# A change to a kernel

A Trainium2 kernel in Tile. Each change is traced through the code before it is run; then its result is given, and at the end why.

## The inputs

From the reference program:

~~~python
kernel_name = 'mk_conv_preact_d4_conv_nchw32_c1f305'
~~~

The reference program's inputs, by name, type and shape:

~~~text
x: float32 [8, 32, 256, 256]
L0_conv_w1r: float32 [32, 32, 32, 32]
L0_conv_w1i: float32 [32, 32, 32, 32]
L0_conv_w2r: float32 [32, 32, 32, 32]
L0_conv_w2i: float32 [32, 32, 32, 32]
L0_conv_bias: float32 [1, 32, 1, 1]
L1_conv_kernel: float32 [5, 5]
L2_conv_weight_ih: float32 [96, 96]
L2_conv_bias_ih: float32 [96]
L2_conv_weight_hh: float32 [96, 32]
L2_conv_bias_hh: float32 [96]
L3_conv_W: float32 [32, 160, 1, 1]
L3_conv_b: float32 [32]
~~~

## The kernel

This version passes the check below. Parts that the changes do not touch are left out, as marked.

~~~python
from contextlib import ExitStack
import numpy as np
import concourse.bass as bass
import concourse.tile as tile
from concourse import mybir
from concourse._compat import with_exitstack
F32 = mybir.dt.float32
AF = mybir.ActivationFunctionType
ALU = mybir.AluOpType
AX = mybir.AxisListType
PSUM = bass.MemoryType.PSUM
DRAM = bass.MemoryType.DRAM
P = 128
B, C, H, W = 8, 32, 256, 256
NG = 16
KM = 32
EPS = 1e-5
BIG = 3.0e38
AFTER = mybir.DependencyInfo(mybir.DependencyClass.Sync, mybir.DependencyReason.DATA)
A = 4
Q = H // A
NT = 9
TS = 28
ORDER = tuple(8 * i + 2 * g + c for i in range(C // 8) for c in range(2) for g in range(4))
BLOCKS = (8, 0, 1, 2, 3, 4, 5, 6, 7)
class Consts:
    pass
def load_consts(tc, pool, d):
    nc = tc.nc
    k = Consts()
    for name in ("sign", "sel", "msel", "fw", "gw", "eh", "ident", "ident32", "pair", "valid", "conv"):
        t = pool.tile(list(d[name].shape), F32, name=f"c_{name}")
        nc.sync.dma_start(out=t, in_=d[name])
        setattr(k, name, t)
    k.mean = pool.tile([P, P], F32, name="c_mean")
    nc.vector.memset(k.mean, 1.0 / (2 * H * W))
    k.dc = pool.tile([P, P], F32, name="c_dc")
    nc.vector.memset(k.dc, 0.0)
    nc.vector.memset(k.dc[0:1], 1.0 / (H * W))
    k.ones = pool.tile([P, P], F32, name="c_ones")
    nc.vector.memset(k.ones, 1.0)
    k.mhalf = pool.tile([P, NG], F32, name="c_mhalf")
    nc.vector.memset(k.mhalf, -0.5)
    return k
def finish_stats(tc, pool, psum, k, mv, n, lhsT, tag, ptag="stat", pbufs=1):
    nc = tc.nc
    sq = pool.tile([P, n], F32, name=f"sq_{tag}", tag=f"sq_{tag}")
    nc.vector.tensor_tensor(sq, mv[:, :, 0], mv[:, :, 0], ALU.mult)
    nc.vector.tensor_tensor(mv[:, :, 1], mv[:, :, 1], sq, ALU.add)
    ps = psum.tile([P, n, 2], F32, name=f"stat_{tag}", tag=ptag, bufs=pbufs)
    nc.tensor.matmul(ps, lhsT=lhsT, rhs=mv, start=True, stop=True)
    st = pool.tile([P, n, 2], F32, name=f"st_{tag}", tag=f"st_{tag}")
    nc.vector.tensor_copy(st, ps)
    sq2 = pool.tile([P, n], F32, name=f"sq2_{tag}", tag=f"sq2_{tag}")
    nc.vector.tensor_tensor(sq2, st[:, :, 0], st[:, :, 0], ALU.mult)
    ve = pool.tile([P, n], F32, name=f"ve_{tag}", tag=f"ve_{tag}")
# ... lines 57 to 60 left out
def forward_and_mix(tc, k, d, smd, xmean):
    nc = tc.nc
    CH = 4
    NK = C // CH
    HB = H // 32
    KC = 4
    AHEAD = 7
    SLICES = 4
    HW = float(H * W)
    with ExitStack() as ctx:
        one = ctx.enter_context(tc.tile_pool(name="m1", bufs=1))
        wp = ctx.enter_context(tc.tile_pool(name="mw", bufs=1))
        xf = one.tile([P, 2, B, KM, KM], F32, name="xf")
        wts = {}
        def load_weights(q, wp):
            wts[q] = wp.tile([P, KM, KC, C], F32, name=f"wt_{q}", tag="wt")
            nc.sync.dma_start(out=wts[q].rearrange("p y j o -> p (y j o)"), in_=d["wm"][q])
        with ExitStack() as inner:
            fwd = inner.enter_context(tc.tile_pool(name="a1c", bufs=1))
            xp = inner.enter_context(tc.tile_pool(name="a1x", bufs=AHEAD))
            wk = inner.enter_context(tc.tile_pool(name="a1w", bufs=2))
            sm = inner.enter_context(tc.tile_pool(name="a1s", bufs=2))
            ps = inner.enter_context(tc.tile_pool(name="a1p", bufs=1, space=PSUM))
            fh = fwd.tile([P, 2, HB, P], F32, name="fh")
            nc.sync.dma_start(out=fh, in_=d["fh"])
            junk = [fwd.tile([P, 2, 2 * H], F32, name=f"junk_{i}") for i in range(2)]
            units = [(b, n) for b in range(B) for n in range(NK)]
            zero = fwd.tile([P, B], F32, name="zero")
            xs, ys, sps, squares, turned = {}, {}, {}, {}, {}
            def load(u):
                b, n = units[u]
                xs[u] = xp.tile([P, 2, CH, H], F32, name=f"xa_{u}", tag="xa")
                nc.sync.dma_start(out=xs[u].rearrange("p t c h -> p (t c h)"), in_=d["xt"][b, n])
            def over_columns(u):
                b, n = units[u]
                if n == 0:
                    ys[b] = wk.tile([P, NK, 2, HB, KM], F32, name=f"y_{b}", tag="y")
                    squares[b] = sm.tile([P, NG], F32, name=f"sq_{b}", tag="sq")
                xt = xs.pop(u)
                yp = ps.tile([P, 2, H], F32, name=f"yp_{u}", tag="yp", bufs=3)
# ... lines 101 to 119 left out
            def over_rows(b, i, lo=0, hi=NK):
                if b not in sps:
                    sps[b] = ps.tile([P, CH, 512], F32, name=f"sp_{b}", tag="sp")
# ... lines 123 to 134 left out
            def turn(b):
                sp = sps.pop(b)
                xb = wk.tile([P, KM, KM], F32, name=f"xb_{b}", tag="xb")
                nc.vector.transpose(
                    xb.rearrange("p y x -> p (y x)"),
                    sp[:, :, 0 : NK * KM].rearrange("p i (n y) -> p y n i", y=KM),
                )
                ex = sm.tile([P, 4, NG, 2], F32, name=f"ex_{b}", tag="ex")
                nc.vector.tensor_copy(ex, squares.pop(b).unsqueeze(1).unsqueeze(3).to_broadcast([P, 4, NG, 2]))
                nc.vector.tensor_copy(zero[:, b : b + 1], xb[:, 0, 0:1])
                turned[b] = xb, ex
            def statistics(b):
                xb, ex = turned[b]
                ms = ps.tile([P, 2], F32, name=f"ms_{b}", tag="st")
# ... lines 149 to 152 left out
                st = sm.tile([P, 3], F32, name=f"st_{b}", tag="st")
# ... lines 154 to 157 left out
                rs = sm.tile([P, 1], F32, name=f"rs_{b}", tag="rs")
# ... lines 159 to 161 left out
                turned[b] = xb, rs
            def normalise(b):
                xb, rs = turned.pop(b)
                xb = xb.rearrange("p y x -> p (y x)")
                nc.vector.tensor_scalar_mul(xb, xb, rs)
                nc.scalar.activation(xf[:, 0, b].rearrange("p y x -> p (y x)"), xb, AF.Copy, scale=k.sign)
                for s in range(2):
                    for ri in range(2):
                        r, r2 = 64 * s + 32 * ri, 64 * s + 32 * (1 - ri)
                        nc.gpsimd.dma_start(
                            out=xf[r : r + 32, 1, b].rearrange("p y x -> p (y x)"), in_=xb[r2 : r2 + 32]
                        )
            with tc.manual_schedule(engines=None):
# ... lines 175 to 199 left out
                by_group = fwd.tile([P, B, NG], F32, name="by_group")
# ... lines 201 to 206 left out
                xm = ps.tile([P, B, NG], F32, name="xm", tag="st")
                nc.tensor.matmul(xm, lhsT=k.ones, rhs=by_group, start=True, stop=True)
                nc.vector.tensor_copy(xmean, xm)
        wp2 = ctx.enter_context(tc.tile_pool(name="mw2", bufs=5))
        sp = ctx.enter_context(tc.tile_pool(name="ms", bufs=2))
        ps = ctx.enter_context(tc.tile_pool(name="mp", bufs=4, space=PSUM))
        NQ = KM // KC
        KY = KM // 2
        with tc.manual_schedule(engines=None):
            for q in range(1, 6):
                load_weights(q, wp2)
            for q in range(NQ):
# ... lines 219 to 221 left out
                mps = [
                    [ps.tile([P, 2 * B, 2, KY], F32, name=f"mp_{q}_{s}_{h}", tag=f"mp{s}") for h in range(2)]
# ... lines 224 to 236 left out
                for s in range(2):
                    sm = sp.tile([P, B, 2, KM], F32, name=f"sm_{q}_{s}", tag=f"sm{s}")
# ... lines 239 to 251 left out
def inverse_and_conv(tc, k, d, smd, xmean, x2d, stb):
    nc = tc.nc
    CH = 8
    G = CH // 2
    QP = Q + 2
    HW = float(H * W)
    BANKS = ((0, 2), (2, 6), (6, 9))
    PIECES = ((0, 3), (3, 6), (6, 9))
    BEFORE = ((0,), (2,), (4,), (6,), (7,), (8,), (), ())
    BEHIND = ((1,), (3,), (5,), (), (), (), (), ())
    with ExitStack() as ctx:
        one = ctx.enter_context(tc.tile_pool(name="a2c", bufs=1))
        xp = ctx.enter_context(tc.tile_pool(name="a2x", bufs=1))
        wk = ctx.enter_context(tc.tile_pool(name="a2w", bufs=2))
        sm = ctx.enter_context(tc.tile_pool(name="a2s", bufs=3))
        ps = ctx.enter_context(tc.tile_pool(name="a2p", bufs=1, space=PSUM))
        bias = one.tile([P, C], F32, name="bias0")
        nc.sync.dma_start(out=bias, in_=d["b0"].partition_broadcast(P))
        junk = one.tile([P, 16, Q], F32, name="junk")
        x1s = []
        for i in range(5):
            t = one.tile([P, NT, CH, QP], F32, name=f"x1_{i}")
# ... lines 274 to 278 left out
        def x1_of(u, ch):
            return x1s[(2 * u + ch) % 5][0]
        def pair_of(u, ch, g, lo, hi, q0=1, rows=slice(0, P)):
            return x1s[(2 * u + ch) % 5][1][rows, 2 * lo : 2 * hi, g, q0 : q0 + Q]
        def by_pair(t):
            return t.rearrange("p (k c g) -> p k c g", c=2, g=G)
        def twice(t, n):
            return t.rearrange("p (k g) -> p k g", g=G).unsqueeze(2).to_broadcast([P, n, 2, G])
        def load_spectrum(b):
            t = xp.tile([P, C, 2, KM], F32, name=f"spec_{b}", tag="spec")
            for ri in range(2):
                for ro in range(2):
                    nc.sync.dma_start(
                        out=t[64 * ri : 64 * ri + 64, :, ro], in_=smd[b, ri ^ ro].rearrange("s x o y -> (s x) o y")
                    )
            specs[b] = t
        def spectrum(b):
            t = specs[b]
            nc.vector.tensor_scalar_mul(t[64:128, :, 1], t[64:128, :, 1], -1.0)
            y0 = ps.tile([P, C], F32, name=f"y0_{b}", tag="st")
            nc.tensor.matmul(y0, lhsT=k.dc, rhs=t[:, :, 0, 0], start=True, stop=True)
            yb = sm.tile([P, C], F32, name=f"yb_{b}", tag="yb")
            nc.vector.tensor_tensor(yb, y0, bias, ALU.add)
            pairs = by_pair(yb)
            m1 = sm.tile([P, NG], F32, name=f"m1_{b}", tag="m1")
# ... lines 304 to 307 left out
            up = sm.tile([P, C], F32, name=f"dcu_{b}", tag="dcu")
# ... lines 309 to 312 left out
        def load(u, i):
            b, h = units[u]
            lo, hi = PIECES[i]
            for ch in range(2):
                t = xp.tile([P, hi - lo, CH, Q], F32, name=f"xb_{u}_{ch}_{i}", tag=f"xb{ch}{i}")
                nc.gpsimd.dma_start(
                    out=t.rearrange("p t c q -> p (t c q)"), in_=d["xl"][b, 2 * h + ch, :, lo * CH * Q : hi * CH * Q]
                )
                for p in range(lo, hi):
                    xs[u, ch, p] = t[:, p - lo]
        def begin(u):
            state[u] = dict(
                tt=wk.tile([P, A, CH, Q], F32, name=f"tt_{u}", tag="tt"),
                sq=sm.tile([P, 2, G, 2], F32, name=f"sq1_{u}", tag="sq1"),
                s1=sm.tile([P, 2, 4, 2, G], F32, name=f"s1_{u}", tag="s1"),
                r=[None, None],
            )
        def over_rows(u, c):
            b, h = units[u]
            tp = ps.tile([P, 2, H], F32, name=f"tp_{u}_{c}", tag="s")
# ... lines 333 to 342 left out
        def over_columns(u, p):
            tt = state[u]["tt"]
            ups = [ps.tile([P, CH * Q], F32, name=f"up_{u}_{p}_{ch}", tag="up", bufs=2) for ch in range(2)]
# ... lines 346 to 362 left out
        def squares(u, ch, n):
            lo, hi = ((0, 1), (1, NT))[n]
            for g in range(G):
                nc.scalar.activation(
                    junk[:, : 2 * (hi - lo)],
                    pair_of(u, ch, g, lo, hi),
                    AF.Square,
                    accum_out=state[u]["sq"][:, ch, g, n : n + 1],
                )
        def scale(u, ch):
            sq = state[u]["sq"]
            vp = ps.tile([P, G], F32, name=f"v1_{u}_{ch}", tag="st")
            for n in range(2):
                nc.tensor.matmul(vp, lhsT=k.valid[:, n, :], rhs=sq[:, ch, :, n], start=n == 0, stop=n == 1)
            ve = sm.tile([P, G], F32, name=f"ve1_{u}_{ch}", tag=f"ve1{ch}")
            nc.vector.tensor_scalar(ve, vp, 0.0, EPS, ALU.max, ALU.add)
            r = sm.tile([P, G], F32, name=f"r1_{u}_{ch}", tag=f"r1{ch}")
            nc.gpsimd.tensor_tensor(r, ve, k.mhalf[:, :G], ALU.pow)
            state[u]["r"][ch] = r
        def conv_within(u, ch, g):
            vps = []
            for lo, hi in BANKS:
                vp = ps.tile([P, 2 * (hi - lo), Q], F32, name=f"vp_{u}_{ch}_{g}_{lo}", tag="vp", bufs=4)
                nc.tensor.matmul(vp, lhsT=k.conv[:, 0:P], rhs=pair_of(u, ch, g, lo, hi), start=True, stop=False)
                vps.append(vp)
            return vps
        def conv_across(u, ch, g, vps):
            for (lo, hi), vp in zip(BANKS, vps):
                for r, o, q0 in ((slice(0, 64), slice(64, 128), 2), (slice(64, 128), slice(0, 64), 0)):
                    nc.tensor.matmul(
                        vp[o],
                        lhsT=k.conv[r, P : P + 64],
                        rhs=pair_of(u, ch, g, lo, hi, q0, r),
                        start=False,
                        stop=True,
                    )
            s1 = state[u]["s1"]
            srcs = ((0, 1, vps[0][:, 0:2]), (1, 2, vps[0][:, 2:4]), (2, 6, vps[1]), (6, 9, vps[2]))
            for n, (lo, hi, src) in enumerate(srcs):
                x = pair_of(u, ch, g, lo, hi)
                nc.vector.scalar_tensor_tensor(
                    x, src, state[u]["r"][ch][:, g : g + 1], x, ALU.mult, ALU.add, accum_out=s1[:, 0, n, ch, g : g + 1]
                )
        def squares2(u, ch, g):
            for n, (lo, hi) in enumerate(((0, 1), (1, 2), (2, 9))):
                nc.scalar.activation(
                    junk[:, : 2 * (hi - lo)],
                    pair_of(u, ch, g, lo, hi),
                    AF.Square,
                    accum_out=state[u]["s1"][:, 1, n, ch, g : g + 1],
                )
        def store(u, ch):
            b, h = units[u]
            c0 = 2 * CH * h + CH * ch
            for a in range(A):
                for p, t in enumerate(BLOCKS):
                    lo, hi = 0 if t == 0 else 2, 32 if t == NT - 1 else 30
                    nc.sync.dma_start(
                        out=x2d[b, a, c0 : c0 + CH, TS * t + lo : TS * t + hi].rearrange("c w q -> w c q"),
                        in_=x1_of(u, ch)[32 * a + lo : 32 * a + hi, p, :, 1 : 1 + Q],
                    )
        def statistics(u):
            b, h = units[u]
            s1 = state.pop(u)["s1"]
            n8 = 2 * G
            sp = ps.tile([P, 2, n8], F32, name=f"s2_{u}", tag="st")
            for kind in range(2):
                for n in range(4 - kind):
                    nc.tensor.matmul(
                        sp[:, kind],
                        lhsT=k.valid[:, 2 + min(n, 2), :],
                        rhs=s1[:, kind, n].rearrange("p c g -> p (c g)"),
                        start=n == 0,
                        stop=n == 3 - kind,
                    )
            st = sm.tile([P, 2, n8], F32, name=f"st2_{u}", tag="st2")
            nc.vector.tensor_copy(st, sp)
            ve = sm.tile([P, n8], F32, name=f"ve2_{u}", tag="ve2")
            nc.vector.tensor_tensor(ve, st[:, 0], st[:, 0], ALU.mult)
            nc.vector.tensor_tensor(ve, st[:, 1], ve, ALU.subtract)
            nc.vector.tensor_scalar(ve, ve, 0.0, EPS, ALU.max, ALU.add)
            nc.gpsimd.tensor_tensor(st[:, 1], ve, k.mhalf[:, :n8], ALU.pow)
            for kind in range(2):
                for a in range(A):
                    nc.vector.tensor_copy(
                        by_pair(stb[:, kind, b, a, 2 * CH * h : 2 * CH * (h + 1)]), twice(st[:, kind], 2)
                    )
        def transform(u, p, again):
            over_columns(u, p)
            if p == 0:
                for ch in range(2):
                    squares(u, ch, 0)
            if again < n:
                for i, (_, hi) in enumerate(PIECES):
                    if p == hi - 1:
                        load(again, i)
        n = len(units)
        with tc.manual_schedule(engines=None):
            load_spectrum(0)
            for i in range(3):
                load(0, i)
            spectrum(0)
            for u in range(2):
# ... lines 466 to 471 left out
            for ch in range(2):
                squares(0, ch, 1)
                scale(0, ch)
            for u in range(n):
                for g in range(2 * G):
# ... lines 477 to 484 left out
                    squares2(u, g // G, g % G)
                    if g == 1 and u > 0:
                        scale(u, 1)
                    if g == 2:
                        if u > 0:
                            statistics(u - 1)
                        if u % 2 == 0 and u + 2 < n:
                            spectrum(units[u + 2][0])
                    if g == G and u + 2 < n:
                        begin(u + 2)
                    if g >= G and u + 2 < n:
                        over_rows(u + 2, 2 * (g - G))
                    if g == 5 and u + 1 < n:
                        squares(u + 1, 0, 1)
                    if g == 7 and u % 2 and u + 3 < n:
                        load_spectrum(units[u + 3][0])
                    if g % G == G - 1:
                        store(u, g // G)
                if u + 1 < n:
                    scale(u + 1, 0)
                    squares(u + 1, 1, 1)
            statistics(n - 1)
def recurrence(tc, k, d, x2d, x3d, fwd, stb, mean1, mv3):
    nc = tc.nc
    WB = 8
    NB = W // WB
    NH = 4
    NC = 2
    BC = B // NC
    with ExitStack() as ctx:
        one = ctx.enter_context(tc.tile_pool(name="bc", bufs=1))
        blk = ctx.enter_context(tc.tile_pool(name="bb", bufs=2))
        wk = ctx.enter_context(tc.tile_pool(name="bw", bufs=2))
        ps = ctx.enter_context(tc.tile_pool(name="bp", bufs=1, space=PSUM))
        def rows(i):
            return slice(32 * i, 32 * i + 32)
        wih = one.tile([P, 3, 3, C], F32, name="wih")
        whh = one.tile([P, 3, C], F32, name="whh")
        wmain = one.tile([P, 3, P], F32, name="wmain")
        nc.vector.memset(wmain, 0.0)
        for i in range(A):
            nc.sync.dma_start(out=wih[rows(i)], in_=d["wihT"].rearrange("(t c) (g o) -> c t g o", t=3, g=3))
            nc.sync.dma_start(out=whh[rows(i)], in_=d["whhT"].rearrange("c (g o) -> c g o", g=3))
            for j in range(A):
                if abs(i - j) < 2 and (i, j) not in ((1, 2), (2, 1)):
                    t = i - j + 1
                    nc.sync.dma_start(
                        out=wmain[rows(i), :, rows(j)],
                        in_=d["wihT"][32 * t : 32 * t + 32].rearrange("c (g o) -> c g o", g=3),
                    )
        bih = one.tile([P, 3], F32, name="bih")
        bhh = one.tile([P, 3], F32, name="bhh")
        nc.sync.dma_start(out=bih, in_=d["bih"])
        nc.sync.dma_start(out=bhh, in_=d["bhh"])
        brz = one.tile([P, 3], F32, name="brz")
        nc.vector.tensor_tensor(brz[:, 0:2], bih[:, 0:2], bhh[:, 0:2], ALU.add)
        nc.vector.tensor_scalar_mul(brz[:, 2:3], brz[:, 1:2], -1.0)
        scp = ps.tile([P, 3, B], F32, name="scp", tag="r0")
        for kind in range(3):
            for b in range(B):
                nc.tensor.matmul(
                    scp[:, kind, b : b + 1],
                    lhsT=stb[:, kind, b].rearrange("p a c -> p (a c)"),
                    rhs=k.ident[:, 0:1],
                    start=True,
                    stop=True,
                )
        sc = one.tile([P, 3, B], F32, name="sc2")
        nc.vector.tensor_copy(sc, scp)
        nc.vector.tensor_copy(mean1, sc[:, 2])
        shift = one.tile([P, B], F32, name="shift2")
        nc.vector.scalar_tensor_tensor(shift, sc[:, 0], -1.0, sc[:, 1], ALU.mult, ALU.mult)
        hs = [[one.tile([P, BC, Q + 2], F32, name=f"hs_{x}_{i}") for i in range(NH)] for x in range(NC)]
        for t in hs[0] + hs[1]:
            nc.vector.memset(t, 0.0)
        bst = one.tile([P, B, NB, 6], F32, name="bst")
        raws, norms, psums = {}, {}, {}
        def load(bi):
            t = blk.tile([P, B, WB, Q], F32, name=f"xw_{bi}", tag="xw", bufs=4)
            nc.sync.dma_start(
                out=t.rearrange("p b w q -> p b (w q)"),
                in_=x2d[:, :, :, bi * WB : (bi + 1) * WB, :].rearrange("b a c w q -> (a c) b (w q)"),
            )
            raws[bi] = t
            norms[bi] = blk.tile([P, B, WB, Q], F32, name=f"xn_{bi}", tag="xn")
        def normalise(bi, b):
            ins = nc.scalar.activation(
                norms[bi][:, b], raws[bi][:, b], AF.Identity, bias=shift[:, b : b + 1], scale=sc[:, 1, b : b + 1]
            )
            if bi:
                tc.keep_in_program_order(ins)
        def mm(out, i, j, lhsT, rhs, start, stop):
            return nc.tensor.matmul(out[rows(j)], lhsT=lhsT, rhs=rhs[rows(i)], start=start, stop=stop)
        R, Z, N = 0, 1, 2
        GATES = ((R, "r"), (Z, "z"), (N, "ni"))
        CROSS = ((0, 3, 0, 0), (2, 2, 1, 1), (0, 1, 2, 1), (2, 0, 3, 2))
        def own(n, gate):
            w, x = divmod(n, NC)
            if w >= W:
                return
            key = ("r", "z", "nh")[gate]
            out = psums[n, key] = ps.tile([P, BC, Q], F32, name=f"{key}_{n}", tag=f"{key}{x}")
            cur = norms[w // WB][:, x * BC : (x + 1) * BC, w % WB, :]
            for i in range(A):
                mm(out, i, i, whh[rows(i), gate, :], cur, True, gate == N)
        sem = tc.alloc_semaphore("own_parts")
        sigz = {}
        def main(n, prev):
            for gate, key in GATES:
                if gate == N:
                    psums[n, key] = ps.tile([P, BC, Q], F32, name=f"ni_{n}", tag=f"ni{n % NC}")
                nc.tensor.matmul(
                    psums[n, key], lhsT=wmain[:, gate, :], rhs=prev[:, :, 1 : 1 + Q], start=gate == N, stop=False
                )
        def cross(n, prev):
            for gate, key in GATES:
                if gate == Z:
                    own(n + 1, gate)
                for t, i, j, q0 in CROSS:
                    ins = mm(psums[n, key], i, j, wih[rows(i), t, gate, :], prev[:, :, q0 : q0 + Q], False, True)
                    if (gate, i) == (R, 3):
                        if n == NC:
                            ins._wait_ge(sem, 1)
                        else:
                            tc.add_manual_dep(ins.ins, sigz.pop(n - 1).ins.name, AFTER, reason="row groups of a bank")
                if gate != Z:
                    own(n + 1, gate)
        def step(w, x):
            bi, wi = w // WB, w % WB
            bs = slice(x * BC, (x + 1) * BC)
            raw, cur = raws[bi][:, bs, wi, :], norms[bi][:, bs, wi, :]
            new = hs[x][w % NH][:, :, 1 : 1 + Q]
            if w == 0:
                nc.vector.tensor_copy(new, cur)
            else:
                n, prev = NC * w + x, hs[x][(w - 1) % NH]
                if n == NC:
                    for gate in (R, Z, N):
                        own(n, gate)
                    tc.keep_in_program_order(nc.tensor.drain().then_inc(sem, 1))
                main(n, prev)
                cross(n, prev)
                p = {g: psums.pop((NC * w + x, g)) for g in ("r", "z", "ni", "nh")}
                r = wk.tile([P, BC, Q], F32, name=f"rs_{w}_{x}", tag=f"rs{x}")
                z = wk.tile([P, BC, Q], F32, name=f"zs_{w}_{x}", tag=f"zs{x}")
                m = wk.tile([P, BC, Q], F32, name=f"n_{w}_{x}", tag=f"n{x}")
                zm = wk.tile([P, BC, Q], F32, name=f"zm_{w}_{x}", tag=f"zm{x}")
                a = wk.tile([P, BC, Q], F32, name=f"a_{w}_{x}", tag=f"a{x}")
                nc.scalar.activation(r, p["r"], AF.Sigmoid, bias=brz[:, 0:1])
                nc.vector.scalar_tensor_tensor(m, p["nh"], bhh[:, 2:3], r, ALU.add, ALU.mult)
                nc.vector.tensor_tensor(m, p["ni"], m, ALU.add)
                sigz[n] = nc.scalar.activation(z, p["z"], AF.Sigmoid, bias=brz[:, 1:2])
                nc.scalar.activation(zm, p["z"], AF.Sigmoid, bias=brz[:, 2:3], scale=-1.0)
                nc.scalar.activation(m, m, AF.Tanh, bias=bih[:, 2:3])
                nc.gpsimd.tensor_tensor(a, zm, cur, ALU.mult)
                late()
                nc.vector.tensor_tensor(m, m, z, ALU.mult)
                nc.vector.tensor_tensor(new, m, a, ALU.add)
            nc.gpsimd.tensor_tensor(raw, raw, new, ALU.add)
        pieces, tops = [], {}
        def late():
            if pieces:
                tc.keep_in_program_order(pieces.pop(0)())
        def store(bi, dst, t):
            for a in range(A):
                for b2 in range(2):
                    nc.sync.dma_start(
                        out=dst[bi, :, b2, a].rearrange("(i c) n -> c i n", c=C),
                        in_=t[rows(a), 4 * b2 : 4 * b2 + 4].rearrange("p i w q -> p i (w q)"),
                    )
        def running(bi, wi):
            def piece():
                if wi == 0:
                    tops[bi] = blk.tile([P, B, WB, Q], F32, name=f"fm_{bi}", tag="fm", bufs=3)
                t, x = tops[bi], raws[bi][:, :, wi]
                last = t[:, :, wi - 1] if wi else tops[bi - 1][:, :, WB - 1] if bi else x
                ins = nc.vector.tensor_tensor(t[:, :, wi], x, last, ALU.max)
                if wi == WB - 1:
                    store(bi, fwd, t)
                return ins
            pieces.append(piece)
        def finish(bi):
            raw = raws[bi]
            store(bi, x3d, raw)
            for b in range(B):
                pieces.append(
                    lambda b=b: nc.vector.bn_stats(bst[:, b, bi, :], raw[:, b].rearrange("p w q -> p (w q)"))
                )
        load(0)
        for b in range(B):
            normalise(0, b)
        for bi in range(NB):
            if bi + 1 < NB:
                load(bi + 1)
            for wi in range(WB):
                for x in range(NC):
                    step(bi * WB + wi, x)
                running(bi, wi)
                if bi + 1 < NB and wi < WB // 2:
                    for b in (2 * wi, 2 * wi + 1):
                        normalise(bi + 1, b)
            finish(bi)
        while pieces:
            late()
        for b in range(B):
            nc.vector.bn_aggr(mv3[:, b, :], bst[:, b])
def maxima_and_mix(tc, k, d, x3d, fwd, mv3, mean1, out):
    nc = tc.nc
    WB = 8
    NB = W // WB
    with ExitStack() as ctx:
        one = ctx.enter_context(tc.tile_pool(name="cc", bufs=1))
        blk = ctx.enter_context(tc.tile_pool(name="cb", bufs=2))
        op = ctx.enter_context(tc.tile_pool(name="co", bufs=3))
        ps = ctx.enter_context(tc.tile_pool(name="cp", bufs=2, space=PSUM))
        w3 = one.tile([P, 5, C], F32, name="w3")
        b3 = one.tile([P, 1], F32, name="b3")
        for j in range(4):
            q = slice(32 * j, 32 * j + 32)
            nc.sync.dma_start(out=w3[q], in_=d["w3T"].rearrange("(t c) o -> c t o", t=5))
            nc.sync.dma_start(out=b3[q], in_=d["b3"].unsqueeze(1))
        sta, _ = finish_stats(tc, one, ps, k, mv3, B, k.pair, "c", "o1", 2)
        st = one.tile([P, 2, 2], F32, name="st3")
        for i in range(4):
            q = slice(32 * i, 32 * i + 32)
            nc.vector.tensor_copy(st[q], sta[q, i::4, :])
        shift = one.tile([P, 2], F32, name="shift3")
        nc.vector.scalar_tensor_tensor(shift, st[:, :, 0], -1.0, st[:, :, 1], ALU.mult, ALU.mult)
        wsc = one.tile([P, 2, 5, C], F32, name="wsc")
        for b2 in range(2):
            nc.vector.tensor_scalar_mul(wsc[:, b2], w3, st[:, b2, 1:2])
            nc.vector.tensor_tensor(wsc[:, b2, 0], wsc[:, b2, 0], k.ident32, ALU.add)
        wsum = one.tile([P, A, C], F32, name="wsum")
        nc.vector.tensor_tensor(wsum[:, 0], w3[:, 0], w3[:, 1], ALU.add)
        for t in range(2, 5):
            nc.vector.tensor_tensor(wsum[:, 0], wsum[:, 0], w3[:, t], ALU.add)
        for j in range(1, A):
            nc.vector.tensor_copy(wsum[:, j], wsum[:, 0])
        sel = one.tile([P, 2, 4], F32, name="sel")
        nc.vector.memset(sel, 0.0)
        for i in range(4):
            q = slice(32 * i, 32 * i + 32)
            nc.vector.tensor_copy(sel[q, :, i], shift[q])
        bp = ps.tile([P, 2, 4], F32, name="bp", tag="o0")
        nc.tensor.matmul(
            bp.rearrange("p b i -> p (b i)"),
            lhsT=wsum.rearrange("p j o -> p (j o)"),
            rhs=sel.rearrange("p b i -> p (b i)"),
            start=True,
            stop=True,
        )
        bres = one.tile([P, 2, 4], F32, name="bres")
        nc.vector.tensor_scalar_add(bres, bp, b3[:, 0:1])
        nc.vector.tensor_tensor(bres, bres, mean1.rearrange("p (b i) -> p b i", b=2), ALU.add)
        QP = Q + 2
        cuts = one.tile([P, 2, 2 * WB, QP], F32, name="cuts")
# ... lines 741 to 744 left out
        top = one.tile([P, 2, WB, QP], F32, name="top")
        nc.vector.memset(top, -BIG)
        xs = {}
        def load(bi):
            for src, tag, bufs in ((x3d, "x3", 2), (fwd, "fw", 2)):
                t = xs[bi, tag] = blk.tile([P, 2, A, WB, Q], F32, name=f"{tag}_{bi}", tag=tag, bufs=bufs)
                nc.sync.dma_start(out=t.rearrange("p b a w q -> p b a (w q)"), in_=src[bi])
        after = None
        with tc.manual_schedule(engines=None):
            load(NB - 1)
            for bi in range(NB - 1, -1, -1):
                if bi > 0:
                    load(bi - 1)
                xt, fw = xs.pop((bi, "x3")), xs.pop((bi, "fw"))
                rev = blk.tile([P, 2, A, WB, Q], F32, name=f"rv_{bi}", tag="rv")
                if after is not None:
                    nc.vector.tensor_tensor(rev[:, :, :, WB - 1, :], after, xt[:, :, :, WB - 1, :], ALU.max)
                else:
                    nc.vector.tensor_copy(rev[:, :, :, WB - 1, :], xt[:, :, :, WB - 1, :])
                for w in range(WB - 2, -1, -1):
                    nc.vector.tensor_tensor(rev[:, :, :, w, :], rev[:, :, :, w + 1, :], xt[:, :, :, w, :], ALU.max)
                after = rev[:, :, :, 0, :]
                x = [xt[:, :, a] for a in range(A)]
                down = blk.tile([P, 3, 2, WB, Q], F32, name=f"dn_{bi}", tag="dn", bufs=1)
                up = blk.tile([P, 3, 2, WB, Q], F32, name=f"up_{bi}", tag="up", bufs=1)
                dq = blk.tile([P, 2, WB, QP], F32, name=f"dq_{bi}", tag="dq", bufs=1)
                uq = blk.tile([P, 2, WB, QP], F32, name=f"uq_{bi}", tag="uq", bufs=1)
                tt = nc.vector.tensor_tensor
                tt(down[:, 1], x[0], x[1], ALU.max)
                tt(up[:, 1], x[2], x[3], ALU.max)
                tt(top[:, :, :, 1 : 1 + Q], down[:, 1], up[:, 1], ALU.max)
                df, uf, tf = (t.rearrange("p b w q -> p (b w q)") for t in (dq, uq, top))
                nc.vector.tensor_tensor_scan(df, cutf[:, 0], tf, -BIG, ALU.min, ALU.max)
                nc.vector.tensor_tensor_scan(uf[:, ::-1], cutf[:, 1, ::-1], tf[:, ::-1], -BIG, ALU.min, ALU.max)
                before, after4 = dq[:, :, :, 0:Q], uq[:, :, :, 2 : 2 + Q]
                tt(down[:, 0], before, x[0], ALU.max)
                tt(down[:, 1], before, down[:, 1], ALU.max)
                tt(down[:, 2], down[:, 1], x[2], ALU.max)
                tt(up[:, 2], after4, x[3], ALU.max)
                tt(up[:, 1], after4, up[:, 1], ALU.max)
                tt(up[:, 0], up[:, 1], x[1], ALU.max)
                downs = [down[:, 0], down[:, 1], down[:, 2], dq[:, :, :, 1 : 1 + Q]]
                ups = [uq[:, :, :, 1 : 1 + Q], up[:, 0], up[:, 1], up[:, 2]]
                fws, rvs = [fw[:, :, a] for a in range(A)], [rev[:, :, a] for a in range(A)]
                pts = [
                    [ps.tile([P, 2 * H], F32, name=f"o_{bi}_{b2}_{i}", tag=f"o{i}") for i in range(4)] for b2 in range(2)
                ]
                def mix(b2, t, src, first=False, last=False):
                    for j in range(A):
                        for i in range(4):
                            q = slice(32 * i, 32 * i + 32)
                            nc.tensor.matmul(
                                pts[b2][i][32 * j : 32 * j + 32].rearrange("p (w q) -> p w q", q=Q),
                                lhsT=wsc[q, b2, t, :],
                                rhs=src[j][q, b2],
                                start=first,
                                stop=last,
                            )
                for t, src in ((0, x), (3, fws), (4, rvs)):
                    for b2 in range(2):
                        mix(b2, t, src, first=t == 0)
                for b2 in range(2):
                    mix(b2, 1, downs)
                    mix(b2, 2, ups, last=True)
                    ot = op.tile([P, 4, 2 * H], F32, name=f"ot_{bi}_{b2}", tag="ot")
                    for i in range(4):
                        nc.scalar.activation(ot[:, i], pts[b2][i], AF.Identity, bias=bres[:, b2, i : i + 1])
                    nc.scalar.dma_start(out=out[bi, b2], in_=ot)
@with_exitstack
def kernel_body(ctx: ExitStack, tc: tile.TileContext, d: dict, out: bass.AP):
    pool = ctx.enter_context(tc.tile_pool(name="const", bufs=1))
    dram = ctx.enter_context(tc.tile_pool(name="scratch", bufs=1, space=DRAM))
    k = load_consts(tc, pool, d)
    xmean = pool.tile([P, B, NG], F32, name="xmean")
    mean1 = pool.tile([P, B], F32, name="mean1")
    mv3 = pool.tile([P, B, 2], F32, name="mv3")
    smd = dram.tile([B, 2, 2, KM, C, KM], F32, name="smd")
    x2d = dram.tile([B, A, C, W, Q], F32, name="x2d")
    x3d = dram.tile([W // 8, P, 2, A, 8 * Q], F32, name="x3d")
    fwd = dram.tile([W // 8, P, 2, A, 8 * Q], F32, name="fwd")
    forward_and_mix(tc, k, d, smd, xmean)
    with tc.tile_pool(name="later", bufs=1) as later:
        stb = later.tile([P, 3, B, A, C], F32, name="stb")
# ... lines 828 to 830 left out
def constants():
# ... lines 832 to 834 left out
    def angle(f, t):
        return 2.0 * np.pi * (np.outer(f, t) % 256) / 256.0
    a = angle(n, ky)
    fw = np.stack([np.cos(a), -np.sin(a)], 1).reshape(2, P, 2, KM).transpose(1, 0, 2, 3)
# ... lines 839 to 842 left out
    fh = np.tile(fh.reshape(8, 32, 2, P).transpose(1, 2, 0, 3), (4, 1, 1, 1))
    sign = np.where(np.arange(P) % 64 < 32, 1.0, -1.0)[:, None]
    i = np.arange(P)
    sel = (i[:, None] < C) * (i[:, None] // 2 == np.arange(NG)) / (2.0 * H * W)
# ... lines 847 to 854 left out
    ident32 = np.tile(np.eye(C), (4, 1))
# ... lines 856 to 860 left out
    both = {"fh": fh, "fw": fw, "sign": sign, "sel": sel, "msel": msel, "gw": gw, "eh": eh, "ident": ident, "ident32": ident32, "pair": pair, "valid": valid}
# ... lines 862 to 875 left out
def arrays_of(inputs):
    a = {name: np.asarray(v) for name, v in inputs.items()}
    wc = TS * np.array(BLOCKS)[:, None] + np.arange(32)[None, :]
    order = np.array(ORDER)
# ... lines 880 to 885 left out
    laid = {
# ... lines 887 to 892 left out
        "bih": np.tile(a["L2_conv_bias_ih"][order3].reshape(3, C).T, (4, 1)),
        "whhT": a["L2_conv_weight_hh"][order3][:, order].T,
        "bhh": np.tile(a["L2_conv_bias_hh"][order3].reshape(3, C).T, (4, 1)),
# ... lines 896 to 899 left out
def kernel(**inputs):
# ... lines 901 to 904 left out
    for name, a in arrays_of(inputs).items():
        arrays[f"in_{name}_dram"] = a
        d[name] = nc.dram_tensor(
            f"in_{name}_dram", a.shape, mybir.dt.from_np(a.dtype), kind="ExternalInput"
        ).ap()
    out = nc.dram_tensor("out_0_dram", (W // 8, 2, P, 4, 2 * H), F32, kind="ExternalOutput").ap()
# ... lines 911 to 916 left out
~~~

## The check

Each version is built for the chip and then run in the instruction-level simulator with its race detector on. The run must end, and the outputs must be finite and agree with the reference within bounds. A version can fail by a data race, a semaphore race, a deadlock, NaN or inf, wrong values, a read of memory that it has not written, or a refusal by the build. The simulator fills memory that was never written with NaN and refuses most reads of bytes that still belong to an earlier tile. Tile gives a tile its slot at its first write; tiles of one tag take their slots in the order in which the code first writes them, while other ready work may be reordered; a deadlock over slots is found when the kernel is built.

## Change 1, to the kernel above

~~~diff
--- before.py
+++ after.py
@@ -518,20 +518,21 @@
         ps = ctx.enter_context(tc.tile_pool(name="bp", bufs=1, space=PSUM))
         def rows(i):
             return slice(32 * i, 32 * i + 32)
-        wih = one.tile([P, 3, 3, C], F32, name="wih")
-        whh = one.tile([P, 3, C], F32, name="whh")
-        wmain = one.tile([P, 3, P], F32, name="wmain")
-        nc.vector.memset(wmain, 0.0)
+        weights = one.tile([P, 4, 3, 2 * C], F32, name="weights")
+        nc.vector.memset(weights, 0.0)
+        def put(kind, i, j, src):
+            at = slice(32 * (j % 2), 32 * (j % 2) + 32)
+            nc.sync.dma_start(out=weights[rows(i), kind, :, at], in_=src.rearrange("c (g o) -> c g o", g=3))
+        def tap(t):
+            return d["wihT"][32 * t : 32 * t + 32]
         for i in range(A):
-            nc.sync.dma_start(out=wih[rows(i)], in_=d["wihT"].rearrange("(t c) (g o) -> c t g o", t=3, g=3))
-            nc.sync.dma_start(out=whh[rows(i)], in_=d["whhT"].rearrange("c (g o) -> c g o", g=3))
-            for j in range(A):
-                if abs(i - j) < 2 and (i, j) not in ((1, 2), (2, 1)):
-                    t = i - j + 1
-                    nc.sync.dma_start(
-                        out=wmain[rows(i), :, rows(j)],
-                        in_=d["wihT"][32 * t : 32 * t + 32].rearrange("c (g o) -> c g o", g=3),
-                    )
+            put(0, i, i, tap(1))
+            put(0, i, i ^ 1, tap(2 if i % 2 else 0))
+            put(1, i, i, d["whhT"])
+        put(2, 1, 2, tap(0))
+        put(2, 2, 1, tap(2))
+        put(3, 3, 0, tap(0))
+        put(3, 0, 3, tap(2))
         bih = one.tile([P, 3], F32, name="bih")
         bhh = one.tile([P, 3], F32, name="bhh")
         nc.sync.dma_start(out=bih, in_=d["bih"])
@@ -567,48 +568,71 @@
             )
             raws[bi] = t
             norms[bi] = blk.tile([P, B, WB, Q], F32, name=f"xn_{bi}", tag="xn")
-        def normalise(bi, b):
-            ins = nc.scalar.activation(
-                norms[bi][:, b], raws[bi][:, b], AF.Identity, bias=shift[:, b : b + 1], scale=sc[:, 1, b : b + 1]
+        def normalise(bi, b, half):
+            w = slice(half * WB // 2, (half + 1) * WB // 2)
+            nc.scalar.activation(
+                norms[bi][:, b, w], raws[bi][:, b, w], AF.Identity, bias=shift[:, b : b + 1], scale=sc[:, 1, b : b + 1]
             )
-            if bi:
-                tc.keep_in_program_order(ins)
-        def mm(out, i, j, lhsT, rhs, start, stop):
-            return nc.tensor.matmul(out[rows(j)], lhsT=lhsT, rhs=rhs[rows(i)], start=start, stop=stop)
         R, Z, N = 0, 1, 2
-        GATES = ((R, "r"), (Z, "z"), (N, "ni"))
-        CROSS = ((0, 3, 0, 0), (2, 2, 1, 1), (0, 1, 2, 1), (2, 0, 3, 2))
+        OWN, WITHIN, SAME, NEXT = 1, 0, 2, 3
+        pairs = (slice(0, 64), slice(64, 128))
+        sem, count = tc.alloc_semaphore("tiles"), [0]
+        some = [False]
+        def free(ins):
+            if some[0]:
+                tc.declare_no_dep(ins.ins, group="signals", reason="later matmuls of the same half step end last")
+        def within(out, kind, gate, src, start, stop, wait=None):
+            for i, r in enumerate(pairs):
+                ins = nc.tensor.matmul(out[r], lhsT=weights[r, kind, gate, :], rhs=src[r], start=start, stop=stop)
+                if wait and i == 0:
+                    ins._wait_ge(sem, wait)
+        def across(out, kind, gate, prev, stop, wait=None, signal=False):
+            for i, q0 in ((0, 2), (1, 0)):
+                r = pairs[i]
+                q0 = q0 if kind == NEXT else 1
+                ins = nc.tensor.matmul(
+                    out[pairs[1 - i]],
+                    lhsT=weights[r, kind, gate, :],
+                    rhs=prev[r, :, q0 : q0 + Q],
+                    start=False,
+                    stop=stop,
+                )
+                if wait and i == 0:
+                    ins._wait_ge(sem, wait)
+                if signal and i == 1:
+                    ins.then_inc(sem, 1)
+                    count[0] += 1
+                    tc.add_to_no_dep_group("signals", ins.ins)
+                    tc.no_tile_sem_insts.add(ins.ins.name)
+                    some[0] = True
         def own(n, gate):
             w, x = divmod(n, NC)
             if w >= W:
                 return
             key = ("r", "z", "nh")[gate]
-            out = psums[n, key] = ps.tile([P, BC, Q], F32, name=f"{key}_{n}", tag=f"{key}{x}")
-            cur = norms[w // WB][:, x * BC : (x + 1) * BC, w % WB, :]
-            for i in range(A):
-                mm(out, i, i, whh[rows(i), gate, :], cur, True, gate == N)
-        sem = tc.alloc_semaphore("own_parts")
-        sigz = {}
-        def main(n, prev):
-            for gate, key in GATES:
-                if gate == N:
-                    psums[n, key] = ps.tile([P, BC, Q], F32, name=f"ni_{n}", tag=f"ni{n % NC}")
-                nc.tensor.matmul(
-                    psums[n, key], lhsT=wmain[:, gate, :], rhs=prev[:, :, 1 : 1 + Q], start=gate == N, stop=False
-                )
-        def cross(n, prev):
-            for gate, key in GATES:
-                if gate == Z:
-                    own(n + 1, gate)
-                for t, i, j, q0 in CROSS:
-                    ins = mm(psums[n, key], i, j, wih[rows(i), t, gate, :], prev[:, :, q0 : q0 + Q], False, True)
-                    if (gate, i) == (R, 3):
-                        if n == NC:
-                            ins._wait_ge(sem, 1)
-                        else:
-                            tc.add_manual_dep(ins.ins, sigz.pop(n - 1).ins.name, AFTER, reason="row groups of a bank")
-                if gate != Z:
-                    own(n + 1, gate)
+            if gate == N:
+                t = psums[n, key] = ps.tile([P, 2, BC, Q], F32, name=f"nh_{n}", tag=f"nh{x}")
+                out = t[:, 0]
+            else:
+                out = psums[n, key] = ps.tile([P, BC, Q], F32, name=f"{key}_{n}", tag=f"{key}{x}")
+            within(out, OWN, gate, norms[w // WB][:, x * BC : (x + 1) * BC, w % WB, :], True, gate == N)
+        def gates(n, prev):
+            same = prev[:, :, 1 : 1 + Q]
+            r, z = psums[n, "r"], psums[n, "z"]
+            ni = psums[n, "ni"] = ps.tile([P, BC, Q], F32, name=f"ni_{n}", tag=f"ni{n % NC}")
+            within(r, WITHIN, R, same, False, False)
+            across(z, SAME, Z, prev, False, wait=count[0], signal=True)
+            first = count[0]
+            within(ni, WITHIN, N, same, True, False)
+            across(z, NEXT, Z, prev, False, signal=True)
+            own(n + 1, Z)
+            across(r, SAME, R, prev, False, wait=first, signal=True)
+            within(z, WITHIN, Z, same, False, True, wait=count[0] - 1)
+            across(r, NEXT, R, prev, True)
+            own(n + 1, R)
+            across(ni, SAME, N, prev, False)
+            own(n + 1, N)
+            across(ni, NEXT, N, prev, True)
         def step(w, x):
             bi, wi = w // WB, w % WB
             bs = slice(x * BC, (x + 1) * BC)
@@ -619,32 +643,33 @@
             else:
                 n, prev = NC * w + x, hs[x][(w - 1) % NH]
                 if n == NC:
-                    for gate in (R, Z, N):
+                    for gate in (Z, R, N):
                         own(n, gate)
-                    tc.keep_in_program_order(nc.tensor.drain().then_inc(sem, 1))
-                main(n, prev)
-                cross(n, prev)
-                p = {g: psums.pop((NC * w + x, g)) for g in ("r", "z", "ni", "nh")}
+                    nc.tensor.drain().then_inc(sem, 1)
+                    count[0] += 1
+                gates(n, prev)
+                p = {g: psums.pop((n, g)) for g in ("r", "z", "ni", "nh")}
                 r = wk.tile([P, BC, Q], F32, name=f"rs_{w}_{x}", tag=f"rs{x}")
-                z = wk.tile([P, BC, Q], F32, name=f"zs_{w}_{x}", tag=f"zs{x}")
                 m = wk.tile([P, BC, Q], F32, name=f"n_{w}_{x}", tag=f"n{x}")
                 zm = wk.tile([P, BC, Q], F32, name=f"zm_{w}_{x}", tag=f"zm{x}")
                 a = wk.tile([P, BC, Q], F32, name=f"a_{w}_{x}", tag=f"a{x}")
-                nc.scalar.activation(r, p["r"], AF.Sigmoid, bias=brz[:, 0:1])
-                nc.vector.scalar_tensor_tensor(m, p["nh"], bhh[:, 2:3], r, ALU.add, ALU.mult)
+                nh, z = p["nh"][:, 0], p["nh"][:, 1]
+                rs = nc.scalar.activation(r, p["r"], AF.Sigmoid, bias=brz[:, 0:1])
+                nhr = nc.vector.scalar_tensor_tensor(m, nh, bhh[:, 2:3], r, ALU.add, ALU.mult)
+                zms = nc.scalar.activation(zm, p["z"], AF.Sigmoid, bias=brz[:, 2:3], scale=-1.0)
+                ins = nc.scalar.activation(z, p["z"], AF.Sigmoid, bias=brz[:, 1:2])
+                tc.add_manual_dep(ins.ins, nhr.ins.name, AFTER, reason="one engine in a bank at a time")
+                for reader in (rs, zms, ins):
+                    free(reader)
                 nc.vector.tensor_tensor(m, p["ni"], m, ALU.add)
-                sigz[n] = nc.scalar.activation(z, p["z"], AF.Sigmoid, bias=brz[:, 1:2])
-                nc.scalar.activation(zm, p["z"], AF.Sigmoid, bias=brz[:, 2:3], scale=-1.0)
                 nc.scalar.activation(m, m, AF.Tanh, bias=bih[:, 2:3])
                 nc.gpsimd.tensor_tensor(a, zm, cur, ALU.mult)
-                late()
-                nc.vector.tensor_tensor(m, m, z, ALU.mult)
-                nc.vector.tensor_tensor(new, m, a, ALU.add)
+                if pieces[x]:
+                    pieces[x].pop(0)()
+                nc.vector.tensor_tensor(z, m, z, ALU.mult)
+                free(nc.vector.tensor_tensor(new, z, a, ALU.add))
             nc.gpsimd.tensor_tensor(raw, raw, new, ALU.add)
-        pieces, tops = [], {}
-        def late():
-            if pieces:
-                tc.keep_in_program_order(pieces.pop(0)())
+        pieces, tops = ([], []), {}
         def store(bi, dst, t):
             for a in range(A):
                 for b2 in range(2):
@@ -658,34 +683,37 @@
                     tops[bi] = blk.tile([P, B, WB, Q], F32, name=f"fm_{bi}", tag="fm", bufs=3)
                 t, x = tops[bi], raws[bi][:, :, wi]
                 last = t[:, :, wi - 1] if wi else tops[bi - 1][:, :, WB - 1] if bi else x
-                ins = nc.vector.tensor_tensor(t[:, :, wi], x, last, ALU.max)
+                nc.vector.tensor_tensor(t[:, :, wi], x, last, ALU.max)
                 if wi == WB - 1:
                     store(bi, fwd, t)
-                return ins
-            pieces.append(piece)
+            pieces[0].append(piece)
         def finish(bi):
             raw = raws[bi]
             store(bi, x3d, raw)
             for b in range(B):
-                pieces.append(
+                pieces[1].append(
                     lambda b=b: nc.vector.bn_stats(bst[:, b, bi, :], raw[:, b].rearrange("p w q -> p (w q)"))
                 )
-        load(0)
-        for b in range(B):
-            normalise(0, b)
-        for bi in range(NB):
-            if bi + 1 < NB:
-                load(bi + 1)
-            for wi in range(WB):
-                for x in range(NC):
-                    step(bi * WB + wi, x)
-                running(bi, wi)
-                if bi + 1 < NB and wi < WB // 2:
-                    for b in (2 * wi, 2 * wi + 1):
-                        normalise(bi + 1, b)
-            finish(bi)
-        while pieces:
-            late()
+        with tc.manual_schedule(engines=None):
+            load(0)
+            load(1)
+            for half in range(2):
+                for b in range(B):
+                    normalise(0, b, half)
+            for bi in range(NB):
+                for wi in range(WB):
+                    if wi == WB // 2 and bi + 2 < NB:
+                        load(bi + 2)
+                    for x in range(NC):
+                        step(bi * WB + wi, x)
+                        if bi + 1 < NB:
+                            half, b = divmod(NC * wi + x, B)
+                            normalise(bi + 1, b, half)
+                    running(bi, wi)
+                finish(bi)
+            tc.declare_fence(nc.tensor.drain().ins, group="signals")
+            for piece in pieces[0] + pieces[1]:
+                piece()
         for b in range(B):
             nc.vector.bn_aggr(mv3[:, b, :], bst[:, b])
 def maxima_and_mix(tc, k, d, x3d, fwd, mv3, mean1, out):
~~~

### Trace

1. The hunks in order.
   - `wih`, `whh` and `wmain` become one `weights` tile [128,4,3,64], filled by `put`.
   - `normalise` works on half blocks.
   - `mm`, `main` and `cross` become `within`, `across` and `gates`, with semaphore `tiles`, `count` and the group `signals`.
   - `nh` becomes [P,2,BC,Q], and its second half holds `z` in PSUM.
   - `step` gains a manual dependency and calls to `free`.
   - `pieces` splits into two lists.
   - The driver moves into `manual_schedule`, loads two blocks ahead and ends with a fence.

2. Space. `weights` is 4·3·64·4 = 3072 B. The old tiles were 1152 + 384 + 1536 = 3072 B. Tags `zs0` and `zs1` disappear, so SBUF shrinks. PSUM tags are r0, r1, z0, z1, nh0, nh1, ni0 and ni1. `nh` is 2·4·64·4 = 2048 B, exactly one bank, so eight banks are used. `scp` shares r0 as before.

3. Are the weights the same taps? The column block is j%2.
   - Kind 0 has i→i tap 1, 0→1 and 2→3 tap 0, 1→0 and 3→2 tap 2. The old `t = i - j + 1` gives those values.
   - `put(2,1,2,tap(0))` sits in row block 1, column block 0. `across` with i=0 writes partitions 64..127, so it lands on j=2 with q0=1, matching old (0,1,2,1).
   - `put(2,2,1,tap(2))` lands on j=1, q0=1.
   - `put(3,3,0,tap(0))` is read by i=1 with q0=0, and `put(3,0,3,tap(2))` by i=0 with q0=2. Both match `CROSS`.

   The other entries are zero from the memset, and the `hs` borders are memset to 0. The values agree.

4. Accumulation flags. Bank r: `own` starts, then WITHIN, SAME, and NEXT with stop. Bank z: `own` starts, SAME, NEXT, then WITHIN with stop. Bank ni: WITHIN starts, SAME, then NEXT stops. Each starting pair writes 0..63 and 64..127 once, and the Trainium skill's PSUM page limits the clear to the written quadrants, so the second start spares the first. The `z` half of bank nh has no matmul writes. ScalarE fills it before VectorE reads it.

5. Semaphore values. At n=2 the drain gives 1. z SAME waits 1 and its i=1 matmul makes 2, so `first` = 2. z NEXT makes 3. r SAME waits 2 and makes 4. WITHIN z waits `count[0] - 1` = 3. Step n=3 waits 4, then makes 5, 6 and 7, with waits 5 and 6. Middle trip n=256: the count on entry is 1 + 3·254 = 763, with waits 763, 764 and 765. The last trip, n=511, enters at 1528 and ends at 1531. Every increment a wait needs was issued before it. All come from TensorE, so no foreign increment can meet a wait.

6. Can different row tiles meet in one bank and quadrant? WITHIN and OWN map row half 0→0 and 1→1; SAME and NEXT map 0→1 and 1→0. Each change of mapping needs a completed predecessor.
   - z: `own(n,Z)` then z SAME(n). That waits for r SAME(n-1) i=1, issued after `own(n,Z)`. At n=2 the drain covers it.
   - r: WITHIN R then r SAME waits `first`, from z SAME, issued after WITHIN R and `own(n,R)`.
   - z: NEXT then WITHIN waits for z NEXT's own signal.
   - ni: WITHIN N precedes z NEXT, whose completion the queue awaited before reaching ni SAME.

   The TensorE page states that matmuls start and end in program order, so the last signal speaks for earlier ones. Each wait is on i=0, and i=1 is queued behind it.

7. Do the readers lose a needed order through `free`? Only three i=1 matmuls per step are in `signals`. `rs` still depends on r NEXT, later in the same bank. `zms` and `z` still depend on both WITHIN z matmuls. `new` overwrites an `hs` slot whose readers, three w-steps earlier, end with the ungrouped ni NEXT. nh and ni have no signal writes, so `nhr` and the ni add need no exemption. Later banks are rewritten by TensorE itself, after their readers. The fence on a drain covers the pool's end. How the builder handles these calls is not visible.

8. Bank nh between engines. `nhr` reads half 0 on VectorE while ScalarE could write half 1. `tc.add_manual_dep(ins.ins, nhr.ins.name, AFTER, ...)` orders the write after the read, in the argument order the passing code used. `nc.vector.tensor_tensor(z, m, z, ALU.mult)` follows ScalarE's write by data. It and the final add each have one PSUM input, and the fp32 PSUM writes are legal. `own(n+1, N)` uses the other nh bank and waits for `new(n-1)`.

9. Could program order deadlock? PE in step n waits for `new(n-1)`, which needs only PE work of step n-1. ScalarE issues r, zm, z, tanh; z waits for `nhr`, which waits for r. VectorE issues `nhr`, the ni add, a piece, the product and `new`; GpSimd's `a` needs only zm and `cur`. There is no cycle.

10. `norms` with two slots. `norms[bi+1]` is first written after `step(8bi,0)`. `norms[bi-1]` was last read in step (8bi-1,1). Index `NC*wi+x` runs 0..15, so half 0 fills at wi 0..3 and half 1 at 4..7. The last step of block bi calls `own` on w=8bi+8, in half 0. Block 0 is filled fully beforehand. Block 31 reads `norms[31]`, filled during block 30.

11. `raws` with four slots. Block 2 at wi=4 loads 4 into the slot of 0. The eight `bn_stats` of block 0 are popped in block 1's eight x=1 steps, and its last running maximum at block 1's first x=0 step. Both lie before that load in program order. Block 29 makes the last load, of 31. At the end one running piece and eight statistics remain, emitted in the final loop. `fm` with three slots closes likewise, since running pieces lag by one w.

12. Names and ends. No use of `late`, `mm`, `main` or `sigz` remains. `own(512)` returns at `w >= W`, and each step pops all four banks.

13. Weighing. No fault follows from the printed lines. The riskiest access is the freed reading of r and z past signal matmuls without a Tile semaphore. It closes because `across(r, NEXT, R, prev, True)` and the stopping WITHIN z come later on an engine that completes in order. What remains is the builder's treatment of the no-dependency group. A pass is forecast.

Verdict before the run: it passes the check (chance of passing: 77 in 100).

### Result

The version passed the check. It also gave the right result on a Trainium2 chip.

## Why change 1 passed

A near version failed with a data race:

~~~text
PsumBankConflict: PSUM bank conflict (core 0): PE WRITE(z_2_10674) and the earlier PE WRITE(z_2_10674) both use PSUM bank 1, partitions 64-95, and nothing orders them: the earlier instruction is PE instruction #5411 and engine PE is only synchronized with PE instructions through #5409. PSUM collision: two Tensor Engine matmuls from different row tiles (stationary operands at SBUF partitions 64 and 0, tiling mode 64x64) write the same PSUM bank quadrant (partitions 64-127 and 64-127) without ordering. The PE array runs different row tiles of one tiling mode concurrently; on trn2 this is NRT error 1004 (PSUM_COLLISION) at 4 or more fp32 columns per matmul and silently wrong sums at 1-2 columns [cut]
~~~

From that version to this one (the hunks that bear on the fault; 4 others are left out):

~~~diff
--- before.py
+++ after.py
@@ -577,15 +577,15 @@
         OWN, WITHIN, SAME, NEXT = 1, 0, 2, 3
         pairs = (slice(0, 64), slice(64, 128))
-        done = {}
-        def order(ins, key, after):
-            if key:
-                done.setdefault(key, []).append(ins)
-            for other in done.pop(after, ()):
-                tc.add_manual_dep(ins.ins, other.ins.name, AFTER, reason="row groups of a bank")
-        def within(out, kind, gate, src, start, stop, key=None, after=None):
+        sem, count = tc.alloc_semaphore("tiles"), [0]
+        some = [False]
+        def free(ins):
+            if some[0]:
+                tc.declare_no_dep(ins.ins, group="signals", reason="later matmuls of the same half step end last")
+        def within(out, kind, gate, src, start, stop, wait=None):
             for i, r in enumerate(pairs):
                 ins = nc.tensor.matmul(out[r], lhsT=weights[r, kind, gate, :], rhs=src[r], start=start, stop=stop)
-                order(ins, key, after)
-        def across(out, kind, gate, prev, stop, key=None, after=None):
+                if wait and i == 0:
+                    ins._wait_ge(sem, wait)
+        def across(out, kind, gate, prev, stop, wait=None, signal=False):
             for i, q0 in ((0, 2), (1, 0)):
                 r = pairs[i]
@@ -598,5 +598,12 @@
                     stop=stop,
                 )
-                order(ins, key, after)
+                if wait and i == 0:
+                    ins._wait_ge(sem, wait)
+                if signal and i == 1:
+                    ins.then_inc(sem, 1)
+                    count[0] += 1
+                    tc.add_to_no_dep_group("signals", ins.ins)
+                    tc.no_tile_sem_insts.add(ins.ins.name)
+                    some[0] = True
         def own(n, gate):
             w, x = divmod(n, NC)
@@ -609,19 +616,20 @@
             else:
                 out = psums[n, key] = ps.tile([P, BC, Q], F32, name=f"{key}_{n}", tag=f"{key}{x}")
-            within(out, OWN, gate, norms[w // WB][:, x * BC : (x + 1) * BC, w % WB, :], True, gate == N, "own z" if gate == Z else None)
+            within(out, OWN, gate, norms[w // WB][:, x * BC : (x + 1) * BC, w % WB, :], True, gate == N)
         def gates(n, prev):
             same = prev[:, :, 1 : 1 + Q]
             r, z = psums[n, "r"], psums[n, "z"]
             ni = psums[n, "ni"] = ps.tile([P, BC, Q], F32, name=f"ni_{n}", tag=f"ni{n % NC}")
-            within(r, WITHIN, R, same, False, False, "within r")
-            across(z, SAME, Z, prev, False, after="own z")
-            within(ni, WITHIN, N, same, True, False, "within n")
-            across(z, NEXT, Z, prev, False, "across z")
+            within(r, WITHIN, R, same, False, False)
+            across(z, SAME, Z, prev, False, wait=count[0], signal=True)
+            first = count[0]
+            within(ni, WITHIN, N, same, True, False)
+            across(z, NEXT, Z, prev, False, signal=True)
             own(n + 1, Z)
-            across(r, SAME, R, prev, False, after="within r")
-            within(z, WITHIN, Z, same, False, True, after="across z")
+            across(r, SAME, R, prev, False, wait=first, signal=True)
+            within(z, WITHIN, Z, same, False, True, wait=count[0] - 1)
             across(r, NEXT, R, prev, True)
             own(n + 1, R)
-            across(ni, SAME, N, prev, False, after="within n")
+            across(ni, SAME, N, prev, False)
             own(n + 1, N)
             across(ni, NEXT, N, prev, True)
@@ -638,4 +646,6 @@
                     for gate in (Z, R, N):
                         own(n, gate)
+                    nc.tensor.drain().then_inc(sem, 1)
+                    count[0] += 1
                 gates(n, prev)
                 p = {g: psums.pop((n, g)) for g in ("r", "z", "ni", "nh")}
~~~

A PSUM bank is written from two row tiles whenever the mapping changes. `own` and `WITHIN` reach partitions 64-127 from stationary rows 64-127; `SAME` and `NEXT` reach them from rows 0-63. The TensorE and PSUM pages supply the rule: between writes from different row tiles of one tiling mode into one bank quadrant, program order alone is not enough, and completion must be awaited.

This version makes each change of mapping inside one accumulation group wait on a completion increment. For `z_2`, `nc.tensor.drain().then_inc(sem, 1)` precedes the `wait=count[0]` of the `SAME` pair. `WITHIN` z then waits for `count[0] - 1` = 3, the signal of z `NEXT`. The r bank is held by `wait=first`.

The near version had neither drain nor semaphore, only `tc.add_manual_dep` through `order`, keyed `"own z"`, `"within r"`, `"across z"` and `"within n"`. Its message reports two `z_2` writes from stationary partitions 64 and 0, with PE synchronized only through #5409 while the earlier write is #5411. So the wait in force stopped short of that write. The message does not name the pair. It is likely `own` z against z `SAME`, or z `NEXT` against `WITHIN` z. Why the recorded dependencies gave no wait that covers that write is not printed.

The trace in hindsight. Step 6 decided it, bank by bank; step 5's counts recompute: 763, 764 and 765 at n=256, 1528 on entry at n=511, 1531 at the end. Step 12's "each step pops all four banks" is false: the two steps with `w == 0` open and pop none, which is harmless. The other steps hold. Steps 7 and 13 rested on how the builder treats the `signals` group; the simulator pass and the correct result on the chip settle that doubt for this kernel.

To carry over. When matmuls of different row tiles of one tiling mode accumulate into one PSUM bank quadrant, find for each change of mapping something that shows the last matmul of the earlier mapping complete, such as an explicit drain, or a wait on an increment made by that matmul or by a matmul or drain issued behind it; a declared dependency between two TensorE matmuls is not shown to be such a wait.
